# A change to a kernel

A Trainium2 kernel in raw Bass. Each change is traced through the code before it is run; then its result is given, and at the end why.

## The inputs

From the reference program:

~~~python
kernel_name = 'mk_xattn_ffn_d1_seqx_r4_282c24'
~~~

The reference program's inputs, by name, type and shape:

~~~text
x: float32 [32, 256, 256]
ctx_1024: float32 [32, 120, 256]
L0_xattn_Wq: float32 [256, 256]
L0_xattn_Wk: float32 [256, 256]
L0_xattn_Wv: float32 [256, 256]
L0_xattn_Wp: float32 [256, 256]
L0_xattn_bp: float32 [256]
L0_ffn_norm_weight: float32 [256]
L0_ffn_router_weight: float32 [16, 256]
L0_ffn_router_bias: float32 [16]
L0_ffn_fc1_weight: float32 [16, 1024, 256]
L0_ffn_fc1_bias: float32 [16, 1024]
L0_ffn_fc2_weight: float32 [16, 256, 1024]
L0_ffn_fc2_bias: float32 [16, 256]
~~~

## The kernel

This version passes the check below. Parts that the changes do not touch are left out, as marked.

~~~python
import concourse.bass as bass
from concourse import mybir
from contextlib import ExitStack
FP32 = mybir.dt.float32
FP32R = mybir.dt.float32r
BF16 = mybir.dt.bfloat16
FP16 = mybir.dt.float16
I32 = mybir.dt.int32
U32 = mybir.dt.uint32
ALU = mybir.AluOpType
ACT = mybir.ActivationFunctionType
AX = mybir.AxisListType
P = 128
B, S, D = 32, 256, 256
M = 120
H, DH = 16, 16
KD = D // P
TB = S // P
N = B * S
NT = N // P
E = 16
F = 1024
KF = F // P
CAP = N // E
NC = 8
CT = N // NC
TC = NT // NC
GT = CAP // P
GROUPS = ((0, 2), (2, 4), (4, 8), (8, 12), (12, 16))
SA, SB = 32, 16
EPS = 1e-5
SCALE = DH ** -0.5
HP = P // 2
HN, HALVES, HE = 4, 2, 2
MAX_ROW = 3
NQ = TB * HN
# ... lines 37 to 43 stand in the diff
BASE = 3
FIRST_W1, FIRST_W2, SECOND_W1 = 3, 8, 20
FE = 2
def search_views(tiles):
    hf4, XG = tiles[0], tiles[1:3]
    logits, columns = (hf4[:, 2 * v:2 * (v + 1), :].rearrange("p n s -> p (n s)") for v in range(2))
    halves = [XG[u][:, :, :].rearrange("p g d -> p (g d)")[:, HT * v:HT * (v + 1)] for u in range(2) for v in range(2)]
    return logits, columns, halves[0], halves[1], halves[2:4]
def attention_phase(nc, ctx, sem, bank, ident, L, search_tiles, search_consts, x, ctxT, wq, wk, wv, wp, bp, nw, rw, rb, out, xn_table):
    def sb(name, shape, dt):
        return ctx.enter_context(nc.sbuf_tensor(name, shape, dt))
    def pair(name, shape, dt):
        return [sb(f"{name}{u}", shape, dt) for u in range(2)]
    wq_sb, wk_sb, wv_sb, wp_sb = (sb(n, [P, KD, D], FP32) for n in ("wq_sb", "wk_sb", "wv_sb", "wp_sb"))
    bp_sb = sb("bp_sb", [P, D], FP32)
    nw_sb = sb("nw_sb", [P, KD], FP32)
    rw_sb = sb("rw_sb", [P, KD, E], FP32)
    rb_sb = sb("rb_sb", [P, E], FP32)
    minus_half = sb("minus_half", [P, TB], FP32)
    warm = sb("warm", [P, 1], FP32)
    no_max = sb("no_max", [H, S], FP32)
    ones = sb("ones", [HALVES, H * M], FP32)
    X = pair("X", [P, TB, D], FP32)
    XB = pair("XB", [P, TB, D], FP32)
    CTX = pair("CTX", [P, KD, M], FP32)
    bn1, mv1, rstd1 = pair("bn1", [P, TB, 6], FP32), pair("mv1", [P, TB, 2], FP32), pair("rstd1", [P, TB], FP32)
    ve1 = pair("ve1", [P, TB], FP32)
    XN = pair("XN", [P, TB, D], FP32)
    XNT = pair("XNT", [P, KD, S], FP32)
    QH, QL = sb("QH", [P, HE, S], FP32R), sb("QL", [P, HE, S], FP32R)
    KH, KL = sb("KH", [P, HE, M], FP32R), sb("KL", [P, HE, M], FP32R)
    QX = pair("QX", [P, HN * HE, S], FP32R)
    KX = pair("KX", [P, HN, HALVES, HE, M], FP32R)
    VA = pair("VA", [P, H, DH, 2], FP32)
    NM = pair("NM", [P, TB, H], FP32)
    NMT = sb("NMT", [H, S], FP32R)
    PT = pair("PT", [P, H, S], FP32)
    PVS = sb("PVS", [P, 2, 2 * S], FP32)
    OC, RC, RR = (sb(n, [P, KD, S], FP32) for n in ("OC", "RC", "RR"))
    OT = pair("OT", [P, KD, S], FP32)
    X1 = pair("X1", [P, TB, D], FP32)
    bn2, mv2, rstd2 = pair("bn2", [P, TB, 6], FP32), pair("mv2", [P, TB, 2], FP32), pair("rstd2", [P, TB], FP32)
    ve2 = pair("ve2", [P, TB], FP32)
    XN2 = pair("XN2", [P, TB, D], FP32)
    XN2T = pair("XN2T", [P, KD, S], FP32)
    LT, LPF, odd, _, (not_sign, even) = search_views(search_tiles)
    LP, mx = LPF.rearrange("p (j q) -> p j q", j=TC), search_tiles[3]
    EARLY = TC - TB
    smax_bank = bank[0:2]
    logits_t = bank[0:2]
    def score_bank(b, n):
        return bank[0:2] if known(b) and b == B - 1 and n % 2 else bank[2:4]
    pv_bank = [bank[4], bank[6]]
    value_bank, proj_bank = bank[4], bank[4]
    xn_bank, max_bank, logit_bank = bank[5], bank[5], bank[5]
    key_bank = bank[6]
    query_bank, xn2_bank = bank[7], bank[7]
    wk_loaded, w_loaded = sem("wk_loaded"), sem("w_loaded")
    x_loaded = [sem(f"x_loaded{u}") for u in range(2)]
    xb_loaded = [sem(f"xb_loaded{u}") for u in range(2)]
    ctx_loaded = [sem(f"ctx_loaded{u}") for u in range(2)]
    x1_stored = [sem(f"x1_stored{u}") for u in range(2)]
    xn2_stored = [sem(f"xn2_stored{u}") for u in range(2)]
    qx_moved = [sem(f"qx_moved{u}") for u in range(2)]
    kx_moved = [sem(f"kx_moved{u}") for u in range(2)]
    max_moved = [sem(f"max_moved{u}") for u in range(2)]
    ones_moved = sem("ones_moved")
    oc_moved, rc_moved = sem("oc_moved"), [sem(f"rc_moved{g}") for g in range(KD)]
    pool_const, dve_const, search_const = sem("pool_const"), sem("dve_const"), sem("search_const")
    stats1_a, stats1_ready = sem("stats1_a"), sem("stats1_ready")
    ve1_ready, rstd1_ready = sem("ve1_ready"), sem("rstd1_ready")
    xn_ready, xb_ready = sem("xn_ready"), sem("xb_ready")
    xnT_done, xnT_ready = sem("xnT_done"), sem("xnT_ready")
    q_done, qh_ready, ql_ready = sem("q_done"), sem("qh_ready"), sem("ql_ready")
    k_done, kh_ready, kl_ready = sem("k_done"), sem("kh_ready"), sem("kl_ready")
    v_done, va_ready = sem("v_done"), sem("va_ready")
    smax_done, max_ready = sem("smax_done"), sem("max_ready")
    nmT_done, nmT_ready = sem("nmT_done"), sem("nmT_ready")
    score_done, exp_ready = sem("score_done"), sem("exp_ready")
    pv_done, pvs0_ready, pvs1_ready = sem("pv_done"), sem("pvs0_ready"), sem("pvs1_ready")
    rr_ready, oT_ready = sem("rr_ready"), sem("oT_ready")
    proj_done, x1_ready = sem("proj_done"), sem("x1_ready")
    stats2_a, stats2_ready = sem("stats2_a"), sem("stats2_ready")
    ve2_ready, rstd2_ready = sem("ve2_ready"), sem("rstd2_ready")
    xn2_ready = sem("xn2_ready")
    xn2T_done, xn2T_ready = sem("xn2T_done"), sem("xn2T_ready")
# ... lines 130 to 136 stand in the diff
    def known(b):
        return isinstance(b, int)
    def batch(i, c, off):
        b, j = 2 * i + c - off, i + (c - off) // 2
        return b, (c - off) % 2, j, not known(b) or 0 <= b < B
    def run(eng, step, first, last):
        lo = last + 2 + (last + 2) % 2
        hi = (B + first) // 2 * 2
        for s in range(first, lo):
            step(s // 2, s % 2)
        with eng.Fori(lo // 2, hi // 2) as i:
            step(i, 0)
            step(i, 1)
        for s in range(hi, B + last):
            step(s // 2, s % 2)
    def move_queries(eng, u, term, part):
        eng.dma_start(QX[u][term:P:4, :, :].bitcast(FP32).rearrange("p (n e) q -> p n (e q)", e=HE),
                      part[:, :, :].bitcast(FP32).rearrange("p e q -> p (e q)")).then_inc(qx_moved[u], 16)
    block = ctx.enter_context(nc.Block())
    @block.sync
    def _(sp):
        def load_x(b, u):
            sp.dma_start(X[u][:, :, :], x[bass.ds(b, 1), :, :].rearrange("o (t p) d -> p (o t) d", p=P)) \
                .then_inc(x_loaded[u], 16)
        def load_ctx(b, u):
            sp.dma_start(CTX[u][:, :, :], ctxT[bass.ds(b, 1), :, :].rearrange("o (k p) m -> p (o k) m", p=P)) \
                .then_inc(ctx_loaded[u], 16)
        load_x(0, 0)
        load_ctx(0, 0)
        for t, w, loaded in ((wk_sb, wk, wk_loaded), (wq_sb, wq, w_loaded), (wv_sb, wv, w_loaded), (wp_sb, wp, w_loaded)):
            sp.dma_start(t[:, :, :], w.rearrange("(k p) c -> p k c", p=P)).then_inc(loaded, 16)
        sp.dma_start(bp_sb[:, :], bp.rearrange("(o d) -> o d", o=1).to_broadcast([P, D])).then_inc(w_loaded, 16)
        load_x(1, 1)
        load_ctx(1, 1)
        sp.dma_start(nw_sb[:, :], nw).then_inc(w_loaded, 16)
# ... lines 172 to 181 stand in the diff
                sp.sem_inc(sp_passed, 1)
        def step(i, c):
            def attended():
                b, u, j, live = batch(i, c, 0)
                if live:
                    hold(pvs1_ready, b + 1)
                    hold(oT_ready, b)
                    for g in range(KD):
                        sp.dma_start(OC[:, g, :], PVS[0:P:2, g, :]).then_inc(oc_moved, 16)
            def row_sums(g):
                b, u, j, live = batch(i, c, 0)
                if live:
                    hold([pvs0_ready, pvs1_ready][g], b + 1)
                    hold(rr_ready, KD * b)
                    sp.dma_start(RC[:, g, :], PVS[1:P:2, g, :]).then_inc(rc_moved[g], 16)
            def clear_maxima():
                b, u, j, live = batch(i, c, -2)
# ... lines 199 to 205 stand in the diff
                if live:
                    hold(ql_ready, b + 1)
                    hold(score_done, HN * (b - 1))
                    move_queries(sp, u, 1, QL)
            def keys(term, part, ready):
                b, u, j, live = batch(i, c, -2)
# ... lines 212 to 219 stand in the diff
                            .then_inc(kx_moved[u], 16)
            def rows():
                b, u, j, live = batch(i, c, -3)
                if live and not (known(b) and b < 2):
                    hold(xn_ready, b - 1)
                    load_x(b, u)
            def residual():
                b, u, j, live = batch(i, c, 0)
                if live:
                    hold(x1_ready, b - 1)
                    sp.dma_start(XB[u][:, :, :], x[bass.ds(b, 1), :, :].rearrange("o (t p) d -> p (o t) d", p=P)) \
                        .then_inc(xb_loaded[u], 16)
            def context():
                b, u, j, live = batch(i, c, -3)
                if live and not (known(b) and b < 2):
                    hold(v_done, b - 1)
                    hold(k_done, b - 1)
                    load_ctx(b, u)
            def store_x1():
                b, u, j, live = batch(i, c, 2)
                if live:
                    hold(x1_ready, b + 1)
                    sp.dma_start(out[bass.ds(b, 1), :, :].rearrange("o (t p) d -> p (o t) d", p=P),
                                 X1[u][:, :, :]).then_inc(x1_stored[u], 16)
            def store_xn2():
                b, u, j, live = batch(i, c, 4)
                if live:
                    hold(xn2_ready, b + 1)
                    sp.dma_start(xn_table.rearrange("(p t) d -> p t d", t=NT)[:, bass.ds(TB * b, TB), :],
                                 XN2[u][:, :, :]).then_inc(xn2_stored[u], 16)
            context()
            rows()
            residual()
            row_sums(0)
            keys(2, KL, kl_ready)
            keys(0, KH, kh_ready)
            row_sums(1)
            store_xn2()
# ... lines 258 to 267 left out
    def _(pool):
# ... lines 269 to 274 left out
        pool.memset(ones[:, :], 1.0).then_inc(pool_const, 1)
# ... lines 276 to 278 left out
        def step(i, c):
# ... lines 280 to 291 left out
                                             ALU.subtract, ALU.mult)
                ins.then_inc(ready, 1)
            def attended():
                b, u, j, live = batch(i, c, 1)
                if live:
                    pool.wait_ge(rr_ready, KD * (b + 1))
                    pool.wait_ge(oc_moved, 16 * KD * (b + 1))
                    wait(pool, proj_done, b - 1)
                    pool.tensor_tensor(OT[u][:, :, :], OC[:, :, :], RR[:, :, :], ALU.mult).then_inc(oT_ready, 1)
            def rows1():
                b, u, j, live = batch(i, c, -2)
                if live:
                    wait(pool, xnT_done, b - 1)
                    pool.wait_ge(rstd1_ready, b + 1)
                    normalise(X[u], mv1[u], rstd1[u], XN[u], xn_ready)
            def rows2():
                b, u, j, live = batch(i, c, 2)
                if live and not (known(b) and b == B - 1):
                    wait(pool, xn2T_done, b - 1)
                    wait(pool, xn2_stored[u], 16 * j)
                    pool.wait_ge(rstd2_ready, b + 1)
                    normalise(X1[u], mv2[u], rstd2[u], XN2[u], xn2_ready)
            def residual():
                b, u, j, live = batch(i, c, 0)
                if live:
                    if known(b) and b == 0:
                        pool.wait_ge(w_loaded, 16 * 7)
                    pool.wait_ge(xb_loaded[u], 16 * (j + 1))
                    pool.tensor_tensor(XB[u][:, :, :], XB[u][:, :, :],
                                       bp_sb[:, :].rearrange("p (o d) -> p o d", o=1).to_broadcast([P, TB, D]),
                                       ALU.add).then_inc(xb_ready, 1)
            def deviations2(off):
                deviations(off, mv2, ve2, rstd2, 1.0 + EPS, EPS * EPS, stats2_ready, ve2_ready, rstd2_ready)
            last = 2 * i + c - (B - 1) if known(i) else -B
            deviations(-2, mv1, ve1, rstd1, 1.0, EPS, stats1_ready, ve1_ready, rstd1_ready)
            rows1()
            attended()
            if last == 1:
# ... lines 330 to 339 stand in the diff
        act.wait_ge(pool_const, NCONST)
        act.activation(warm[:, :], minus_half[:, 0:1], ACT.Exp)
        def step(i, c):
            def exp(k):
                b, u, j, live = batch(i, c, 0)
                if live:
                    act.wait_ge(score_done, HN * b + k // 2 + 1)
                    wait(act, pv_done, HN * (b - 2) + k // 2 + 1)
                    act.activation(PT[u][0:M, HE * k:HE * (k + 1), :], score_bank(b, k // 2)[k % 2][0:M, :], ACT.Exp, scale=SCALE) \
                        .then_inc(exp_ready, 1)
            def keep_pv(half, ready):
                b, u, j, live = batch(i, c, 0)
                if live:
                    act.wait_ge(pv_done, HN * b + 2 * (half + 1))
                    wait(act, oc_moved, 16 * KD * b)
                    wait(act, rc_moved[half], 16 * b)
                    act.activation(PVS[:, half, :], pv_bank[half][:, :], ACT.Copy).then_inc(ready, 1)
            def rows():
                b, u, j, live = batch(i, c, -2)
                if live:
                    act.wait_ge(xnT_done, b + 1)
                    wait(act, q_done, b - 1)
                    act.activation(XNT[u][:, :, :], xn_bank[:, :], ACT.Copy).then_inc(xnT_ready, 1)
            def maxima():
                b, u, j, live = batch(i, c, -1)
                if live:
                    act.wait_ge(nmT_done, b + 1)
                    before = batch(i, c, 0)
                    if before[3]:
                        act.wait_ge(max_moved[before[1]], 16 * (before[2] + 1))
                    act.activation(NMT[:, :], max_bank[0:H, 0:S], ACT.Copy).then_inc(nmT_ready, 1)
                    act.wait_ge(nmT_ready, b + 1)
                    act.dma_start(QX[u][MAX_ROW:P:HP, :, :].bitcast(FP32), NMT[:, :].bitcast(FP32)).then_inc(max_moved[u], 16)
            def queries():
                b, u, j, live = batch(i, c, -2)
                if live:
                    act.wait_ge(q_done, b + 1)
                    before = batch(i, c, -1)
                    if before[3]:
                        act.wait_ge(qx_moved[before[1]], 16 * 4 * (before[2] + 1))
                    act.activation(QH[:, :, :], query_bank[:, :], ACT.Copy).then_inc(qh_ready, 1)
            def move_high():
                b, u, j, live = batch(i, c, -2)
# ... lines 383 to 389 stand in the diff
                b, u, j, live = batch(i, c, -1)
                if live:
                    act.wait_ge(v_done, b + 1)
                    wait(act, pv_done, HN * (b - 1))
                    act.activation(VA[u][0:M, :, :, 0], value_bank[0:M, 0:D], ACT.Copy).then_inc(va_ready, 1)
            def keys():
                b, u, j, live = batch(i, c, -2)
                if live:
                    act.wait_ge(k_done, b + 1)
                    before = batch(i, c, -1)
                    if before[3]:
                        act.wait_ge(kx_moved[before[1]], 16 * 6 * (before[2] + 1))
                    act.activation(KH[:, :, :], key_bank[:, 0:HE * M], ACT.Copy).then_inc(kh_ready, 1)
            def rows2():
                b, u, j, live = batch(i, c, 3)
                if live:
                    act.wait_ge(xn2T_done, b + 1)
                    wait(act, logit_done, b - 1)
                    if known(b) and b == 0:
                        act.wait_ge(w_loaded, 16 * 7)
                    for k in range(KD):
                        ins = act.activation(XN2T[u][:, k, :], xn2_bank[:, k * S:(k + 1) * S], ACT.Copy, scale=nw_sb[:, k:k + 1])
                    ins.then_inc(xn2T_ready, 1)
            exp(0)
            exp(1)
            values()
            keys()
            exp(2)
            exp(3)
            rows2()
            exp(4)
            exp(5)
            keep_pv(0, pvs0_ready)
            exp(6)
            exp(7)
            rows()
            if known(i) and 2 * i + c == B + 2:
                act.wait_ge(lt_done, 1)
                act.activation(LT[:, 0:P * 4], logits_t[0][:, :], ACT.Copy).then_inc(lt_ready, 1)
                act.activation(LT[:, P * 4:P * EARLY], logits_t[1][:, 0:P * (EARLY - 4)], ACT.Copy).then_inc(lt_ready, 1)
            keep_pv(1, pvs1_ready)
            queries()
            maxima()
            move_high()
# ... lines 434 to 442 stand in the diff
                    dve.bn_stats(bn[:, t, :], src[:, t, :]).then_inc(stats_a, 1)
                dve.wait_ge(stats_a, t0)
                dve.sem_inc(dve_passed, 1)
                for t in range(TB):
                    ins = dve.bn_aggr(mv[:, t, :], bn[:, t, :])
                ins.then_inc(ready, 1)
            def row_sums(g):
                b, u, j, live = batch(i, c, 0)
                if live:
                    dve.wait_ge(rc_moved[g], 16 * (b + 1))
                    if g == 0:
                        dve.sem_inc(dve_passed, 1)
                        wait(dve, oT_ready, b)
                    dve.reciprocal(RR[:, g, :], RC[:, g, :]).then_inc(rr_ready, 1)
            def low_queries():
                b, u, j, live = batch(i, c, -2)
                if live:
                    dve.wait_ge(qh_ready, b + 1)
                    before = batch(i, c, -1)
                    if before[3]:
                        dve.wait_ge(qx_moved[before[1]], 16 * 4 * (before[2] + 1))
                    dve.tensor_tensor(QL[:, :, :], query_bank[:, :].rearrange("p (e q) -> p e q", q=S),
                                      QH[:, :, :].bitcast(FP32), ALU.subtract).then_inc(ql_ready, 1)
            def rows():
                b, u, j, live = batch(i, c, -3)
                if live:
                    dve.wait_ge(x_loaded[u], 16 * (j + 1))
                    statistics(X[u], bn1[u], mv1[u], TB * (b + 1), stats1_a, stats1_ready)
            def keep_logits():
                b, u, j, live = batch(i, c, 4)
                if live:
                    dve.wait_ge(logit_done, b + 1)
                    dve.tensor_tensor(L[:, bass.ds(TB * b, TB), :],
                                      logit_bank[:, 0:TB * E].rearrange("p (t e) -> p t e", e=E),
                                      rb_sb[:, :].rearrange("p (o e) -> p o e", o=1).to_broadcast([P, TB, E]),
                                      ALU.add).then_inc(logit_ready, 1)
            def low_keys():
# ... lines 480 to 518 left out
            def turn_logits(batches, lo, hi):
                dve.wait_ge(logit_ready, batches)
                dve.tensor_copy(LP[:, lo:hi, :].rearrange("p j (c e) -> p j c e", e=E),
                                L[:, :, :].rearrange("p (c j) e -> p j c e", j=TC)[:, lo:hi, :, :]).then_inc(lp_ready, 1)
            def row_maxima(lo, hi):
                dve.tensor_reduce(mx[:, lo:hi, 0], L[:, lo:hi, :], axis=AX.X, op=ALU.max).then_inc(mx_ready, 1)
            def odd_logits():
                x = LT[:, 0:HT].bitcast(U32)
                dve.wait_ge(lt_ready, 1)
                dve.tensor_scalar(not_sign.bitcast(U32), x, 31, 1, ALU.logical_shift_right, ALU.bitwise_xor).then_inc(odd_ready, 1)
                dve.tensor_scalar(even.bitcast(U32), x, 1, 1, ALU.logical_shift_right, ALU.logical_shift_left).then_inc(odd_ready, 1)
                dve.wait_ge(odd_ready, 2)
                dve.tensor_tensor(odd.bitcast(U32), even.bitcast(U32), not_sign.bitcast(U32), ALU.bitwise_or).then_inc(odd_ready, 1)
            last = 2 * i + c - (B - 1) if known(i) else -B
            if last == 2:
                keep_logits()
                last_rows()
            for q in range(4):
                row_max(q)
            if last == 4:
                odd_logits()
            if last != 2:
                keep_logits()
            if last == 3:
                turn_logits(B - 1, 0, EARLY)
                row_maxima(0, TB * (B - 1))
            if last == 4:
                turn_logits(B, EARLY, TC)
                row_maxima(TB * (B - 1), TB * B)
                dve.wait_ge(lt_done, 2)
                dve.tensor_copy(LT[:, P * EARLY:CT], logits_t[1][:, P * (EARLY - 4):P * 4]).then_inc(lt_ready, 1)
            for q in range(4, NQ):
                row_max(q)
            rows()
            row_sums(0)
            low_queries()
            if last != 0:
                residual()
# ... lines 557 to 563 stand in the diff
        pe.wait_ge(pool_const, 2)
        pe.wait_ge(wk_loaded, 16)
        def step(i, c):
            def transpose_rows(dst, src, done):
                for k in range(KD):
                    for t in range(TB):
                        ins = pe.transpose(dst[:, k * S + t * P:k * S + (t + 1) * P], src[:, t, k * P:(k + 1) * P],
                                           ident[:, :])
                ins.then_inc(done, 1)
            def keys():
                b, u, j, live = batch(i, c, -3)
                if live:
                    pe.wait_ge(ctx_loaded[u], 16 * (j + 1))
                    if known(b) and b < 3:
                        wait(pe, kl_ready, b)
                    else:
                        pe.wait_ge(pvs1_ready, b - 2)
                    for e in range(HE):
                        for k in range(KD):
                            ins = pe.matmul(key_bank[:, e * M:(e + 1) * M], wk_sb[:, k, e * P:(e + 1) * P], CTX[u][:, k, :],
                                            start=k == 0, stop=k == KD - 1)
                    ins.then_inc(k_done, 1)
            def rows():
                b, u, j, live = batch(i, c, -2)
                if live:
                    pe.wait_ge(xn_ready, b + 1)
                    if known(b) and b < 2:
                        wait(pe, xnT_ready, b)
                    elif known(b) and b < 6:
                        pe.wait_ge(nmT_ready, b - 1)
                    else:
                        pe.wait_ge(logit_ready, b - 5)
                    transpose_rows(xn_bank, XN[u], xnT_done)
            def queries():
                b, u, j, live = batch(i, c, -2)
                if live:
                    if known(b) and b == 0:
                        pe.wait_ge(w_loaded, 16 * 7)
                    pe.wait_ge(xnT_ready, b + 1)
                    if known(b) and b < 5:
                        wait(pe, ql_ready, b)
                    else:
                        pe.wait_ge(xn2T_ready, b - 4)
                    for e in range(HE):
                        for k in range(KD):
                            ins = pe.matmul(query_bank[:, e * S:(e + 1) * S], wq_sb[:, k, e * P:(e + 1) * P], XNT[u][:, k, :],
                                            start=k == 0, stop=k == KD - 1)
                    ins.then_inc(q_done, 1)
            def values():
                b, u, j, live = batch(i, c, -2)
                if live:
                    pe.wait_ge(ctx_loaded[u], 16 * (j + 1))
                    if known(b) and b < 2:
                        wait(pe, va_ready, b)
                    elif known(b) and b == 2:
                        pe.wait_ge(pvs0_ready, 1)
                    else:
                        pe.wait_ge(x1_ready, b - 2)
                    for k in range(KD):
                        ins = pe.matmul(value_bank[0:M, 0:D], CTX[u][:, k, :], wv_sb[:, k, :], start=k == 0, stop=k == KD - 1)
                    ins.then_inc(v_done, 1)
            def max_scores(q):
                b, u, j, live = batch(i, c, -1)
# ... lines 627 to 634 stand in the diff
                    for e in range(HE):
                        ins = pe.matmul(smax_bank[q % 2][:, e * 2 * M:(e + 1) * 2 * M], QX[u][:, HE * n + e, t * P:(t + 1) * P],
                                        KX[u][:, n, :, e, :], start=True, stop=True)
                    ins.then_inc(smax_done, 1)
            def maxima():
                b, u, j, live = batch(i, c, -1)
                if live:
                    pe.wait_ge(max_ready, NQ * (b + 1))
                    if known(b) and b + 1 >= B:
                        pe.wait_ge(logit_ready, b - 4)
                    else:
                        pe.wait_ge(xnT_ready, b + 2)
                    for t in range(TB):
                        ins = pe.transpose(max_bank[0:H, t * P:(t + 1) * P], NM[u][:, t, :], ident[:, :])
                    ins.then_inc(nmT_done, 1)
            def scores(n, off):
                b, u, j, live = batch(i, c, off)
                if live:
                    if n == 0:
                        pe.wait_ge(max_moved[u], 16 * (j + 1))
                    wait(pe, exp_ready, H // HE * b + 2 * (n - (n > 0 and known(b) and b == B - 1)))
                    for e in range(HE):
                        for f in range(HALVES):
                            own = slice(HP * f, HP * (f + 1))
                            ins = pe.matmul(score_bank(b, n)[f][0:M, e * S:(e + 1) * S], KX[u][own, n, f, e, :],
                                            QX[u][own, HE * n + e, :], start=True, stop=True)
                    ins.then_inc(score_done, 1)
            def weigh(k, off):
                b, u, j, live = batch(i, c, off)
                if live:
                    if k == 0:
                        if known(b) and b + 1 >= B:
                            pe.wait_ge(va_ready, b + 1)
                            pe.wait_ge(x1_ready, b - 1)
                        else:
                            pe.wait_ge(va_ready, b + 2)
                    if k == 2:
                        if known(b) and b + 2 >= B:
# ... lines 673 to 681 left out
            def project():
                b, u, j, live = batch(i, c, 1)
                if live:
                    pe.wait_ge(oT_ready, b + 1)
                    if known(b) and b + 1 >= B:
# ... lines 687 to 694 left out
            def rows2():
                b, u, j, live = batch(i, c, 3)
                if live:
                    pe.wait_ge(xn2_ready, b + 1)
                    if known(b) and b + 4 >= B:
# ... lines 700 to 704 left out
            def turn_logits(count, lo, hi):
                pe.wait_ge(lp_ready, count)
# ... lines 707 to 709 left out
            def keep_clock(times):
                for _ in range(times):
                    pe.matmul(bank[3][:, 0:HALVES * M], QX[0][:, 0, 0:P], KX[0][:, 0, :, 0, :], start=True, stop=True)
            def router_logits():
                b, u, j, live = batch(i, c, 3)
                if live:
                    pe.wait_ge(xn2T_ready, b + 1)
                    if known(b) and b + 4 >= B:
# ... lines 718 to 726 left out
            last = 2 * i + c - (B - 1) if known(i) else -B
            rows2()
            if last == 3:
# ... lines 730 to 746 left out
            if last == 1:
                keep_clock(CLOCK)
# ... lines 749 to 761 left out
def search_constants(pool, consts, same_e, same_e_below, same_e16, zero_row):
    pool.memset(same_e[:, :], 0.0).then_inc(consts, 1)
    pool.memset(zero_row[:, :], 0.0).then_inc(consts, 1)
    n = 2
    for k in range(-(NC - 1), NC):
        pool.wait_ge(consts, n)
        pool.affine_select(out=same_e[:, :], in_=same_e[:, :], compare_op=ALU.not_equal, fill=1.0, base=k * E,
                           pattern=[[-1, P]], channel_multiplier=1).then_inc(consts, 1)
        n += 1
    pool.wait_ge(consts, n)
    pool.affine_select(out=same_e_below[:, :], in_=same_e[:, :], compare_op=ALU.is_gt, fill=0.0, base=0,
                       pattern=[[1, P]], channel_multiplier=-1).then_inc(consts, 1)
    pool.tensor_copy(same_e16[:, :], same_e[:, :]).then_inc(consts, 1)
# ... lines 775 to 781 left out
def routed_phase(nc, ctx, sem, bank, ident, L, search_tiles, search_consts, slot_table, first_ranks, xn_table, w1T, b1, w2T, b2, nw, out):
    def sb(name, shape, dt):
        return ctx.enter_context(nc.sbuf_tensor(name, shape, dt))
# ... lines 785 to 788 left out
    same_e, same_e_below, same_e16, zero_row = search_consts
# ... lines 790 to 806 left out
    before = sb("before", [P, GT, P], FP16)
# ... lines 808 to 865 left out
    gathered = [sem(f"gathered{u}") for u in range(2)]
    first_ranked = [sem(f"first_ranked{u}") for u in range(2)]
    first_gated = [sem(f"first_gated{u}") for u in range(2)]
    ranked = [sem(f"ranked{u}") for u in range(2)]
# ... lines 870 to 878 left out
    added, gk_ready = sem("added"), sem("gk_ready")
# ... lines 880 to 883 left out
    def _(sp):
# ... lines 885 to 892 left out
        def load_b(e, u, first=False):
            if not first:
# ... lines 895 to 917 left out
        sp.wait_ge(gathered[1], 16 * GT)
# ... lines 919 to 930 left out
    def _(pool):
        def lookup(dst, table, rows, done, gs=range(GT)):
            for g in gs:
                pool.indirect_dma_start(out=dst[:, g, :], out_offset=None, in_=table,
                                        in_offset=bass.IndirectOffsetOnAxis(ap=rows[:, g:g + 1], axis=0)).then_inc(done, 16)
        def ranks(i, u):
# ... lines 937 to 939 left out
            lookup(RK[u], slot_table, RI[u], ranked[u])
        def gather(i, u):
            e = 2 * i + u
            pool.wait_ge(idx_ready, e + 1)
            pool.wait_ge(xt_done, e - 1)
            pool.sem_inc(pool_passed, 1)
            lookup(XG[u], xn_table, II[u], gathered[u])
        def add_up(i, u, first):
            e = 2 * i + u
            pool.wait_ge(c_ready, e + 1)
            if not first:
                pool.wait_ge(added, 16 * GT * e)
            pool.sem_inc(pool_passed, 1)
            for g in range(GT):
                pool.indirect_dma_start(out=out, in_=C[u][:, g, :], in_offset=None, compute_op=ALU.add,
                                        out_offset=bass.IndirectOffsetOnAxis(ap=IO[u][:, g:g + 1], axis=0)) \
                    .then_inc(added, 16)
        pool.tensor_scalar(minus_half_e[:, :], same_e16[:, :], -0.5, 0.0, ALU.mult, ALU.add).then_inc(weights_ready, 1)
        pool.iota(s_col[:, :], pattern=[[1, GT]], base=0, channel_multiplier=GT,
                  allow_small_or_imprecise_dtypes=True).then_inc(rank_consts, 1)
        pool.iota(first_row[:, :, :], pattern=[[0, 1], [NT, E]], base=0, channel_multiplier=0,
                  allow_small_or_imprecise_dtypes=True).then_inc(rank_consts, 1)
        pool.iota(p_row[:, :], pattern=[[1, P]], base=0, channel_multiplier=0,
                  allow_small_or_imprecise_dtypes=True).then_inc(rank_consts, 1)
        pool.memset(row_of[:, E:E + 2, :], 0).then_inc(rank_consts, 1)
        pool.memset(ones16[:, :], 1.0).then_inc(rank_consts, 1)
        pool.tensor_tensor(expl, L[:, :, :], mx[:, :, :].to_broadcast([P, NT, E]), ALU.subtract).then_inc(lx_ready, 1)
        pool.wait_ge(ex_ready, 1)
        sum_experts(pool, tree, expl, sum_ready)
        pool.wait_ge(w1h_ready, 2)
        pool.tensor_tensor(W1L[:, :, :], W1[:, :, :], W1H[:, :, :].bitcast(FP32), ALU.subtract).then_inc(w1l_ready, 2)
        pool.wait_ge(w2h_ready, 1)
        pool.tensor_tensor(W2L[:, :, :], W2[:, :, :], W2H[:, :, :].bitcast(FP32), ALU.subtract).then_inc(w2l_ready, 1)
        pool.wait_ge(w1h_ready, 4)
        for k in range(KD):
            pool.tensor_tensor(W1_1[:, 1, k, :, :], W1[:, k, :].rearrange("p (f c) -> p f c", c=P),
                               W1_1[:, 0, k, :, :].bitcast(FP32), ALU.subtract).then_inc(w1l_ready, 1)
        pool.wait_ge(rsm_ready, 1)
# ... lines 978 to 985 stand in the diff
        lookup(XG[0], xn_table, II[0], gathered[0])
        lookup(FR[1], first_ranks, row_of[:, 1, :], first_ranked[1], range(GT // 2, GT))
        pool.wait_ge(idx_ready, 2)
# ... lines 989 to 1017 stand in the diff
            add_up(i - 1, 0, False)
            gather(i + 1, 0)
            ranks(i + 2, 0)
            add_up(i - 1, 1, False)
            gather(i + 1, 1)
        ranks(E // 2 - 1, 1)
        add_up(E // 2 - 3, 0, False)
        gather(E // 2 - 1, 0)
        add_up(E // 2 - 3, 1, False)
        gather(E // 2 - 1, 1)
        add_up(E // 2 - 2, 0, False)
        add_up(E // 2 - 2, 1, False)
        add_up(E // 2 - 1, 0, False)
        for g in range(GT):
            pool.wait_ge(last_c, g + 1)
            if g == 0:
                pool.wait_ge(added, 16 * GT * (E - 1))
            pool.indirect_dma_start(out=out, in_=C[1][:, g, :], in_offset=None, compute_op=ALU.add,
                                    out_offset=bass.IndirectOffsetOnAxis(ap=IO[1][:, g:g + 1], axis=0)).then_inc(added, 16)
        pool.wait_ge(added, 16 * GT * E)
    @block.vector
    def _(dve):
        n = [0]
        def then(ins):
            n[0] += 1
            ins.then_inc(step_dve, 1)
            dve.wait_ge(step_dve, n[0])
        def decide(turn, r, alone=False):
            m = 3 * ROUNDS * turn + (BASE + 3 * r)
            own = slice(0 if alone else HT, CT)
            dve.tensor_scalar(junk[:, own], LT[:, own], cand[:, :].bitcast(FP32), None, ALU.is_ge, ALU.add,
                              accum_out=count16[:, :]).then_inc(count_ready, 1)
            dve.tensor_scalar(bit[(r + 1) % 2][:, :], bit[r % 2][:, :], 1, None, ALU.logical_shift_right) \
                .then_inc(bit_ready, 1)
            dve.wait_ge(bit_ready, ROUNDS * turn + (r + 2))
            dve.tensor_scalar(both[:, :], cand[:, :], bit[(r + 1) % 2][:, :], None, ALU.bitwise_xor).then_inc(step_dve, 1)
            dve.wait_ge(total_done, ROUNDS * turn + (r + 2))
# ... lines 1055 to 1138 left out
        def count(u, src, at, rs):
# ... lines 1140 to 1151 left out
        def find_first(u):
            dve.wait_ge(first_ranked[u], 16 * GT)
            count(u, FR, first_place, range(GT))
            dve.wait_ge(place_ready, u + 1)
            numbers(u, u, first_place)
        def pick_first(u):
            dve.wait_ge(first_gated[u], 16 * GT)
            pick(u, u, first_rows[u], first_place)
        def find(i, u, r):
            if r == 0:
                dve.wait_ge(ranked[u], 16 * GT * i)
                dve.sem_inc(dve_passed, 1)
            count(u, RK, place, (r,))
            if r == GT - 1:
                dve.wait_ge(gathered[u], 16 * GT * i)
                dve.wait_ge(place_ready, 2 * i + u + 1)
                numbers(2 * i + u, u, place)
        def find_gates(i, u):
            e = 2 * i + u
            dve.wait_ge(ranked[u], 16 * GT * i)
# ... lines 1172 to 1206 left out
        def contributions(i, u, first=False):
            e = 2 * i + u
            if not first:
                dve.wait_ge(added, 16 * GT * (e - 1))
            if not first or u:
# ... lines 1212 to 1306 left out
        dve.wait_ge(added, 16 * GT * (E - 2))
# ... lines 1308 to 1320 left out
    def _(act):
# ... lines 1322 to 1340 left out
        def hidden(i, u, first=False):
            e = 2 * i + u
            for f in range(KF):
                gelu(i, u, f)
                if f == 0 and not first:
# ... lines 1346 to 1417 left out
    def _(pe):
# ... lines 1419 to 1435 left out
        def columns(i, u, first=False):
            e = 2 * i + u
            pe.wait_ge(gathered[u], 16 * GT * (i + 1))
            if not first:
# ... lines 1440 to 1444 left out
        def three(o, wh, wl, xh, xl, first, last):
            pe.matmul(o, wh, xh, start=first, stop=False)
            pe.matmul(o, wh, xl, start=False, stop=False)
            return pe.matmul(o, wl, xh, start=False, stop=last)
        def product(i, u, f, high, low, first=False):
            e = 2 * i + u
            if not first or f >= 4:
# ... lines 1452 to 1455 left out
        def up(i, u, fs, first=False):
            e = 2 * i + u
            for f in fs:
# ... lines 1459 to 1463 left out
                product(i, u, f, [W1H[:, k, w] for k in range(KD)], [W1L[:, k, w] for k in range(KD)], first)
# ... lines 1465 to 1533 left out
def program(nc, x, ctxT, wq, wk, wv, wp, bp, nw, rw, rb, w1T, b1, w2T, b2, out):
# ... lines 1535 to 1537 left out
    with ExitStack() as ctx:
        def sem(name):
            return ctx.enter_context(nc.semaphore(name))
# ... lines 1541 to 1543 left out
        search_consts = [ctx.enter_context(nc.sbuf_tensor(name, shape, dt)) for name, shape, dt in
# ... lines 1545 to 1548 left out
        with ExitStack() as phase:
            attention_phase(nc, phase, sem, bank, ident, L, search_tiles, search_consts, x, ctxT, wq, wk, wv, wp, bp, nw, rw, rb, out, xn_table)
        with ExitStack() as phase:
            routed_phase(nc, phase, sem, bank, ident, L, search_tiles, search_consts, slot_table, first_ranks, xn_table, w1T, b1, w2T, b2,
# ... lines 1553 to 1581 left out
~~~

## The check

Each version is built for the chip and then run in the instruction-level simulator with its race detector on. The run must end, and the outputs must be finite and agree with the reference within bounds. A version can fail by a data race, a semaphore race, a deadlock, NaN or inf, wrong values, a read of memory that it has not written, or a refusal by the build. The simulator fills memory that was never written with NaN and refuses most reads of bytes that still belong to an earlier tile. The race detector takes semaphore waits and drains, with what follows from them, as order. Queue order serves between TensorE's matmuls and transposes, except in the row-tile case below; on another engine it does not order a compute instruction's write after an earlier compute instruction's read, whatever the distance. It also counts as data races, when nothing orders them, two engines on one PSUM bank and 32-partition quadrant, reads included; two matmuls from different row tiles of one tiling mode into one bank and quadrant; and two Pool instructions in which different Q7 cores both read or both write the same 16 partitions, the cores being counted from each operand's start partition. A wait on an engine's compute instruction covers its earlier compute instructions. Most reads of SBUF or PSUM bytes last written under another tensor's name are refused, padding included.

## Change 1, to the kernel above

~~~diff
--- before.py
+++ after.py
@@ -37,7 +37,7 @@
 NCONST = 7
 GMAX = float(CAP) - 0.5
 ROUNDS = 8
-CLOCK = 16
+CLOCK = 36
 ALONE = 2
 HT = CT // 2
 SMAX = GMAX - NC * HT / 2
@@ -130,7 +130,7 @@
     logit_done, logit_ready = sem("logit_done"), sem("logit_ready")
     lp_ready, lt_done, lt_ready, mx_ready, odd_ready = (sem(n) for n in ("lp_ready", "lt_done", "lt_ready", "mx_ready", "odd_ready"))
     pool_passed, dve_passed, sp_passed = sem("pool_passed"), sem("dve_passed"), sem("sp_passed")
-    CONSTS = 4
+    CONSTS = (2, 4)
     def wait(eng, s, value):
         if not isinstance(value, int) or value > 0:
             eng.wait_ge(s, value)
@@ -172,10 +172,6 @@
         sp.dma_start(rw_sb[:, :, :], rw.rearrange("(k p) e -> p k e", p=P)).then_inc(w_loaded, 16)
         sp.dma_start(rb_sb[:, :], rb.rearrange("(o d) -> o d", o=1).to_broadcast([P, E])).then_inc(w_loaded, 16)
         sp.wait_ge(pool_const, NCONST)
-        sp.wait_ge(dve_const, CONSTS)
-        for u in range(2):
-            sp.dma_start(KX[u][MAX_ROW:P:HP, :, :, :, :].bitcast(FP32).rearrange("p n f e m -> p (n f e m)"), ones[:, :]) \
-                .then_inc(ones_moved, 16)
         def hold(s, value):
             wait(sp, s, value)
             if not known(value):
@@ -199,7 +195,7 @@
                 if live:
                     hold(score_done, HN * (b - 1))
                     if known(b) and b < 2:
-                        hold(dve_const, CONSTS)
+                        hold(dve_const, CONSTS[b])
                     sp.dma_start(QX[u][MAX_ROW:P:HP, :, :].bitcast(FP32), no_max[:, :]).then_inc(qx_moved[u], 16)
             def low_queries():
                 b, u, j, live = batch(i, c, -2)
@@ -212,8 +208,10 @@
                 if live:
                     hold(ready, b + 1)
                     hold(score_done, HN * (b - 1))
-                    if known(b) and b == 0:
-                        hold(dve_const, CONSTS)
+                    if known(b) and b < 2 and term == 2:
+                        hold(dve_const, CONSTS[b])
+                        sp.dma_start(KX[u][MAX_ROW:P:HP, :, :, :, :].bitcast(FP32).rearrange("p n f e m -> p (n f e m)"), ones[:, :]) \
+                            .then_inc(ones_moved, 16)
                     for f in range(HALVES):
                         sp.dma_start(KX[u][HP * f + term:HP * (f + 1):4, :, f, :, :].bitcast(FP32).rearrange("p n e m -> p n (e m)"),
                                      part[HP * f:HP * (f + 1), :, :].bitcast(FP32).rearrange("p e m -> p (e m)")) \
@@ -330,10 +328,10 @@
                 deviations2(2)
             residual()
             rows2()
-            if last == -1:
-                search_constants(pool, search_const, *search_consts)
             if last != 0:
                 deviations2(1)
+            if known(i) and 2 * i + c == -1:
+                search_constants(pool, search_const, *search_consts)
         run(pool, step, -2, 2)
     @block.scalar
     def _(act):
@@ -383,7 +381,7 @@
                 if live:
                     act.wait_ge(qh_ready, b + 1)
                     if known(b) and b < 2:
-                        act.wait_ge(dve_const, CONSTS)
+                        act.wait_ge(dve_const, CONSTS[b])
                     move_queries(act, u, 2, QH)
                     move_queries(act, u, 0, QH)
             def values():
@@ -434,9 +432,9 @@
         run(act, step, -2, 3)
     @block.vector
     def _(dve):
-        for u in range(2):
-            dve.memset(QX[u][:, :, :].bitcast(FP32), 0.0).then_inc(dve_const, 1)
-            dve.memset(KX[u][:, :, :, :, :].bitcast(FP32), 0.0).then_inc(dve_const, 1)
+        def constants(t):
+            dve.memset(t.bitcast(FP32), 0.0).then_inc(dve_const, 1)
+        constants(KX[0][:, :, :, :, :])
         def step(i, c):
             def statistics(src, bn, mv, t0, stats_a, ready):
                 for t in range(TB):
@@ -557,7 +555,13 @@
             row_sums(1)
             if last == 0:
                 residual()
+            first = known(i) and 2 * i + c == -3
+            if first:
+                constants(QX[0][:, :, :])
             low_keys()
+            if first:
+                constants(QX[1][:, :, :])
+                constants(KX[1][:, :, :, :, :])
         run(dve, step, -3, 4)
     @block.tensor
     def _(pe):
@@ -627,8 +631,8 @@
                 if live:
                     t, n = q // HN, q % HN
                     if q == 0:
-                        if known(b) and b == 0:
-                            pe.wait_ge(ones_moved, 32)
+                        if known(b) and b < 2:
+                            pe.wait_ge(ones_moved, 16 * (b + 1))
                         pe.wait_ge(kx_moved[u], 16 * 6 * (j + 1))
                         pe.wait_ge(qx_moved[u], 16 * 4 * (j + 1))
                     wait(pe, max_ready, NQ * b + q - 1)
@@ -978,8 +982,6 @@
         pool.tensor_tensor(probs[:, :, :], expl, rsm[:, :, :].to_broadcast([P, NT, E]), ALU.mult).then_inc(probs_ready, 1)
         pool.wait_ge(first_stored, 16 * FE)
         pool.wait_ge(row_ready, 1)
-        def landed(done, count):
-            pool.wait_ge(done, 16 * GT * count)
         lookup(FR[0], first_ranks, row_of[:, 0, :], first_ranked[0])
         lookup(FR[1], first_ranks, row_of[:, 1, :], first_ranked[1], range(GT // 2))
         pool.wait_ge(idx_ready, 1)
@@ -989,29 +991,19 @@
         lookup(XG[1], xn_table, II[1], gathered[1])
         pool.wait_ge(early_stored, 64)
         pool.wait_ge(probs_ready, 1)
-        landed(gathered[1], 1)
         ranks(1, 0)
-        landed(ranked[0], 1)
         lookup(first_rows[0], slot_table, row_of[:, 0, :], first_gated[0])
-        landed(first_gated[0], 1)
         lookup(first_rows[1], slot_table, row_of[:, 1, :], first_gated[1])
         gather(1, 0)
-        landed(gathered[0], 2)
         ranks(1, 1)
-        landed(ranked[1], 1)
         pool.wait_ge(slot_stored, 16 * NC)
         ranks(2, 0)
-        landed(ranked[0], 2)
         gather(1, 1)
-        landed(gathered[1], 2)
         ranks(2, 1)
         add_up(0, 0, True)
-        landed(added, 1)
         gather(2, 0)
-        landed(gathered[0], 3)
         ranks(3, 0)
         add_up(0, 1, False)
-        landed(added, 2)
         gather(2, 1)
         with pool.Fori(2, E // 2 - 2) as i:
             ranks(i + 1, 1)
~~~

### Trace

1. The hunks, in diff order.
 - `CLOCK` 16 to 36: more `keep_clock` matmuls into `bank[3]`.
 - `CONSTS` becomes `(2, 4)`, thresholds of `dve_const`.
 - SP's opening `dve_const` wait and both `ones` DMAs go.
 - `clear_maxima` waits `CONSTS[b]` before writing `QX[u]`.
 - SP `keys`, for b < 2 and term 2, waits `CONSTS[b]` and issues the `ones` DMA into `KX[u]`, `ones_moved` +16.
 - Pool `search_constants` moves from s = 30 to s = -1.
 - ACT `move_high` waits `CONSTS[b]`.
 - DVE memsets are reordered: KX[0] first, the others in step s = -3.
 - PE `max_scores` waits `ones_moved` at 16*(b+1) for b < 2.
 - The `landed` waits in the routed phase's Pool prologue go.

2. `CLOCK`. `keep_clock` runs at `last == 1`, s = 32, and each matmul writes `bank[3][:, 0:240]` with `start=True` from QX[0] and KX[0]. It repeats the access of the first 16. Scores with off 0 have b = 32 there, not live. TensorE writes land in issue order (the Trainium skill, PSUM page), so the 20 extra add no new pair of accesses.

3. The memset order. `constants(KX[0])` runs before `run(dve, step, -3, 4)`: count 1. At s = -3, s//2 = -2 and s%2 = 1, so `2 * i + c == -3` is true: QX[0] gives 2, QX[1] 3, KX[1] 4. Thus 2 covers exactly both buffers of u = 0, and 4 covers u = 1 as well. `t.bitcast(FP32)` is applied to a sliced AP, as in the removed lines.

4. Could a DMA reach KX or QX before its memset? `clear_maxima`, `keys` and `move_high` use off -2, so b = 0 at s = -2 and b = 1 at s = -1. ACT `move_high` waits 2, then 4. SP `low_queries` moves QL with no constant wait, but `keys(2, ...)` precedes it on SP or `clear_maxima` does; the calls in the left-out lines 258 to 267 follow the printed `keys(2, KL, kl_ready)`, which waits `CONSTS[b]` for the same b. `keys(0, ...)` follows it too. QX[1] and KX[1] receive nothing before count 4.

5. Rows of the `ones` DMA: partitions 3 and 67 of KX[u]. Key terms step by 4 from `HP * f + term`; the printed terms 2 and 0 avoid residue 3. The source `ones` is a Pool memset counted in `pool_const`, and SP still waits `NCONST`. Its reader waits `ones_moved`: b = 0 needs 16, b = 1 needs 32, both ahead of the first matmul at q == 0.

6. Does the constant wait create a cycle? DVE at s = -3 needs `x_loaded[0]` for `rows`; SP issues that load first. The remaining memsets do not wait. If `low_keys` were live at s = -3, it would need `kh_ready` from the first key matmul, which waits on the context load, `wk_loaded` and early constants. No printed wait there leads back to count 4.

7. The sharper question is `ones_moved`: two DMAs now add 16 each, and PE waits for 16. The DMA page of the Trainium skill says that completions are not FIFO and that a shared semaphore can be filled by increments of both DMAs. If the DMA for KX[1] could be issued before PE passes that 16, this is a semaphore race. The KX[1] DMA needs `hold(ready, 2)` with `ready` being `kl_ready`, since only term 2 issues it.

8. `kl_ready` 2 comes from DVE `low_keys` for b = 1. SP and ACT treat keys at off -2; `low_keys` is in left-out lines, but the matching offset puts b = 1 at s = -1. In that DVE step, all of `for q in range(4): row_max(q)` and `range(4, NQ)` precede `low_keys()`. PE `max_scores` has off -1, hence b = 0 at s = -1, and `wait(pe, max_ready, NQ * b + q - 1)` makes its banks depend on row maxima of the same batch. So `row_max` for b = 0 consumes `smax_done` in that step.

9. The chain is: KX[0] ones DMA, PE wait of 16, `max_scores(0)`, `smax_done`, DVE `row_max(0)`, later `low_keys` b = 1, `kl_ready` 2, SP's second DMA. The second increment is ordered after the first wait. The wait for 32 at b = 1 then needs both. Waiting 16 for b = 0 also avoids a cycle: it needs no second DMA. The offsets of `row_max` and `low_keys` are unseen and carry some risk.

10. `search_constants` at s = -1: s//2 = -1, s%2 = 1, in the prologue, run once. It writes the `search_consts` tensors, allocated in `program` outside both phases, and each step waits on `consts`. `deviations2(1)` before it has b = -2, not live. The Pool neighbours touch other tensors, so earlier execution only delays Pool.

11. The `landed` waits. `gather(1, 0)` is e = 2: `xt_done` 1 means expert 0 has consumed XG[0], and `columns` waited `gathered[0]` at 64. `gather(1, 1)` needs `xt_done` 2, `gather(2, 0)` 3, `gather(2, 1)` 4, the same protection for each overwrite and each semaphore's next round.

12. `add_up(0, 1, False)` itself waits `added` at 16*GT; `add_up(1, 0, False)` in the loop waits 2*16*GT. So accumulating DMAs into `out` stay serial from one `add_up` call to the next. `first_gated[0]` and `[1]` each get one lookup, read by `pick_first` after the full 16*GT.

13. `ranks(2, 0)` overwrites RK[0] after `ranks(1, 0)`, with the wait inside `ranks` left out at lines 937 to 939. The main loop calls the same function on alternating buffers with no `landed`, and `find` waits `ranked[u]` at 16*GT*i before reading. RK reuse therefore rests on that unseen wait; the printed lines give no failure. `early_stored`, `probs_ready` and `slot_stored` waits remain where they were.

14. Weighing. The riskiest new access is the second `ones` DMA's increment on a semaphore PE awaits at 16; it is closed by `hold(ready, b + 1)` on `kl_ready` with DVE's `row_max` calls ahead of `low_keys()`. The dropped `landed` waits are covered by waits in `gather` and `add_up`, with `ranks` partly unseen. The forecast is a pass, with a semaphore race as the main alternative.

Verdict before the run: it passes the check (chance of passing: 77 in 100).

### Result

The version failed with a semaphore race.

~~~text
SemaphoreRace: SP (I-87) increments semaphore 118:ones_moved from 16 to 32 and is not ordered after PE (I-2333)'s wait for it >= 16, which can be met by SP (I-67) (incremented it to 16) and also by this update: on hardware the wait may pass after either.
~~~

## Trying a fix

The message sets PE's wait for `ones_moved` >= 16 (I-2333) against SP's I-87, which raises it from 16 to 32. Step 7 names this pair, but steps 8 and 9 wrongly clear it. The second DMA holds for `kl_ready` 2. PE computes keys at offset -3, and likely `low_keys` shares it, so DVE serves b = 1 at s = -2, before the row maxima of b = 0 at s = -1. That hold then says nothing about PE's wait. The DMAs may spread over engines, whose partial increments mix, so 16 proves neither landed. The new line `pe.wait_ge(ones_moved, 16 * (b + 1))` set it off. A repair must wait for both increments or split the semaphore. Waiting for 32 needs no further semaphore and keeps the DMAs in `keys`.

~~~diff
--- before.py
+++ after.py
@@ -632,6 +632,6 @@
                     t, n = q // HN, q % HN
                     if q == 0:
-                        if known(b) and b < 2:
-                            pe.wait_ge(ones_moved, 16 * (b + 1))
+                        if known(b) and b == 0:
+                            pe.wait_ge(ones_moved, 32)
                         pe.wait_ge(kx_moved[u], 16 * 6 * (j + 1))
                         pe.wait_ge(qx_moved[u], 16 * 4 * (j + 1))
~~~

Exactly two DMAs raise `ones_moved`, 32 in all, so no later update can fill the count, and PE's order carries the guarantee to b = 1. The new risk is a deadlock if the second DMA depended on `max_scores` of b = 0. The message speaks against it: such a dependence would order I-87 after PE's wait. What remains is a fault hidden behind this one, chiefly in the unseen waits of `ranks` now that `landed` is gone. Chance of passing: 82 in 100.

The patched version passed the check.

The pass confirms that waiting for both increments removes the race; it does not confirm the offset guessed for the left-out `low_keys`, and the patched version was not run on a chip. "16 proves neither landed" holds only with both DMAs in flight. The patch adds more order than needed: batch 0 waits for KX[1]'s row too, giving up that part of the split. A semaphore per buffer, as `kx_moved` has, would keep it. "A repair must wait for both increments or split the semaphore" is too narrow: a wait on SP for `ones_moved` >= 16 before it issues the second DMA would also order the second increment after the counted one.

## Why change 1 failed

For a wait for at least a count, an increment that the wait did not count is safe when it is ordered after the wait, or after the increments that the wait counted, and races when it is ordered after neither and the wait can be met with it in place of one, or part of one, that it counted. Here PE's wait for 16 counts the KX[0] DMA alone, and the detector found the KX[1] DMA's increment ordered after neither. Before the change PE asked for the total of both DMAs, so no uncounted increment existed.

On a chip. The DMA page of the Trainium skill warns that two in-flight DMAs on one semaphore can satisfy a wait before the first lands. Here harm is unclear: if `low_keys` waits on `kh_ready`, the second DMA starts only after `kx_moved[0]` reached 96, and PE waits for that too. Those key moves follow the first `ones` DMA on SP's queue, and by the page's engine count and strongly ordered increments its rows have likely landed by then. Chip behaviour: not run.

The trace in hindsight. Step 7 asked the right question; step 8 closed it with "the matching offset puts b = 1 at s = -1", a guess about `low_keys`, and step 9 built its chain on that guess. The printed hunk puts `low_keys()` between `constants(QX[0][:, :, :])` and `constants(QX[1][:, :, :])` at s = -3, a split that suggests it is live there with b = 0. Step 6 had itself considered that and did not carry it forward. Tracing SP backwards would have shown that ACT's `keys` at b = 1 itself waits only for `k_done` 2 and `kx_moved[0]` at 96, with no `smax_done` wait among the printed lines. Step 5's 16 and 32 are right as arithmetic, but do not establish which DMA met 16. Step 9's "The second increment is ordered after the first wait" is false. Step 14 repeats it: the wait on `kl_ready` does not close the access.

To carry over. When a wait asks for less than the total that a semaphore will receive, trace the waits that lead to each increment it does not count. Such an increment is safe if it is ordered after the wait, or after the increments that the wait counted; if it is ordered after neither and the wait can be met with it in place of one, or part of one, that it counted, the wait is a race.
